# A change to a kernel

A Trainium2 kernel in raw Bass. Each change is traced through the code before it is run; then its result is given, and at the end why.

## The inputs

The reference program's inputs, by name, type and shape:

~~~text
x: float32 [32, 128, 128]
ctx_1024: float32 [32, 128, 128]
L0_xattn_Wq: float32 [128, 128]
L0_xattn_Wk: float32 [128, 128]
L0_xattn_Wv: float32 [128, 128]
L0_xattn_Wo: float32 [128, 128]
L0_ffn_norm_weight: float32 [128]
L0_ffn_router_w: float32 [8, 128]
L0_ffn_sw1: float32 [128, 512]
L0_ffn_sb1: float32 [512]
L0_ffn_sw2: float32 [512, 128]
L0_ffn_sb2: float32 [128]
L0_ffn_ew1: float32 [8, 128, 512]
L0_ffn_eb1: float32 [8, 512]
L0_ffn_ew2: float32 [8, 512, 128]
L0_ffn_eb2: float32 [8, 128]
L1_xattn_w_q: float32 [128, 128]
L1_xattn_w_k: float32 [128, 128]
L1_xattn_w_v: float32 [128, 128]
L1_xattn_w_o: float32 [128, 128]
L1_ffn_Wg: float32 [8, 128]
L1_ffn_ln_scale: float32 [8, 128]
L1_ffn_ln_bias: float32 [8, 128]
L1_ffn_W1: float32 [8, 128, 32]
L1_ffn_b1: float32 [8, 32]
L1_ffn_W2: float32 [8, 32, 128]
L1_ffn_b2: float32 [8, 128]
~~~

## The kernel

This version passes the check below. Parts that the changes do not touch are left out, as marked.

~~~python
from contextlib import ExitStack
import numpy as np
import concourse.bass as bass
from concourse import mybir
P = 128
B = 32
H, D = 16, 8
BLK = 8
GB = 4
G = B // GB
GT = GB * P
E0, HID = 8, 512
NE = E0 + 1
HB = HID // P
# ... lines 15 to 18 left out
WARM = 10
# ... lines 20 to 29 left out
HALF = B // 2
HBLK = (2 * HALF * P + E0 * (P - 1)) // P
# ... lines 32 to 45 left out
def wait(eng, sem, value):
    if not (isinstance(value, int) and value <= 0):
        eng.wait_ge(sem, value)
# ... lines 49 to 55 left out
class Kernel:
# ... lines 57 to 69 left out
    def sems(self, prefix, names):
        return {n: self.sem(f"{prefix}_{n}") for n in names.split()}
# ... lines 72 to 86 left out
            self.ident16 = self.sb("ident16", [P, P], BF16)
# ... lines 88 to 95 left out
            self.half = self.sb("half", [P, 8])
# ... lines 97 to 104 left out
    def consts(self):
# ... lines 106 to 108 left out
        with nc.Block() as block:
            @block.gpsimd
            def _(pool):
# ... lines 112 to 117 left out
                nc.gpsimd.tensor_copy(self.ident16[:], self.ident[:]).then_inc(done, 1)
                nc.gpsimd.tensor_copy(self.iota8[:], ii[:]).then_inc(done, 1)
                nc.gpsimd.memset(self.half[:], -0.5).then_inc(done, 1)
# ... lines 121 to 131 left out
    def transpose_in(self, pe, bank, src, **kw):
        for j in range(GB):
            last = self.nc.tensor.transpose(self.psum[:, bank, j * P:(j + 1) * P], src[:, j * P:(j + 1) * P],
                                            self.ident[:])
        return last
    def attention(self, l):
        nc, ps = self.nc, self.psum
        rope = l == 0
        s = self.sems(f"a{l}", """w_in stats mv veps rstd xn xn_tr c_tr xT cT mm_q mm_k v_mm
            t1_q t2_q rot_q t1_k t2_k rot_k high_q high_k rest_q rest_k mid_q mid_k low_q low_k v_out
            zeroed head_rows head_cols p1 negmax nm_zero split_high split nm_tr nm_out
            p2 exps v_zero v_st pv u_out u_tr den y y_tr yT o_mm x_add routed0 routed""")
        x_in = [self.sem(f"a{l}_x_in{g}") for g in range(G)]
        c_in = [self.sem(f"a{l}_c_in{r}") for r in range(2)]
# ... lines 146 to 155 stand in the diff
            def sb(name, shape, dtype=F32):
                return local.enter_context(nc.sbuf_tensor(f"a{l}_{name}", shape, dtype))
            v_all = sb("v", [P, B, P])
# ... lines 159 to 176 left out
            t2 = [sb(f"t2_{n}", [P, GT]) for n in "qk"] if rope else None
            rot = [sb(f"rot_{n}", [P, GT]) for n in "qk"] if rope else None
# ... lines 179 to 186 left out
            P1_BANK, P2_BANK, A_BANK, B_BANK, PV_BANK, TAIL_BANK = 0, 2, 4, 5, 6, 7
# ... lines 188 to 191 left out
            qk = "qk"
            def four(ap):
                return ap.rearrange("p (b t) -> p b t", b=GB)
# ... lines 195 to 200 stand in the diff
                @block.sync
                def _(sp):
                    def load_c(g):
                        wait(sp, s["c_tr"], g - 1)
                        sp.dma_start(four(self.c_in[:, g % 2]), self.ins["ctx"][:, bass.ts(g, GB)],
# ... lines 206 to 210 left out
                    if rope:
                        sp.dma_start(self.rope_t[:], self.ins["rope"]).then_inc(s["w_in"], 16)
# ... lines 213 to 215 left out
                    if l == 0:
                        for g in range(1, G):
                            sp.dma_start(self.x[:, bass.ts(g, GB)], self.ins["x"][:, bass.ts(g, GB)],
# ... lines 219 to 250 left out
                def _(pool):
# ... lines 252 to 260 left out
                    def gather(b):
                        wait(pool, s["routed"], b - HALF - YG + 1)
# ... lines 263 to 266 left out
                    def inverse_std(g):
# ... lines 268 to 271 left out
                        nc.gpsimd.tensor_tensor(rstd[:, g % 2], veps[:, g % 2], self.half[:, 0:GB], ALU.pow).then_inc(s["rstd"], 1)
                    def rotate(w, g):
                        n = qk[w]
                        pool.wait_ge(s["t1_" + n], g + 1)
                        pool.wait_ge(s["t2_" + n], g + 1)
                        nc.gpsimd.tensor_tensor(rot[w][:], rot[w][:], t2[w][:], ALU.add).then_inc(s["rot_" + n], 1)
                    def remainder(w, g):
# ... lines 279 to 283 left out
                    def low(w, g):
                        n = qk[w]
                        pool.wait_ge(s["mid_" + n], g + 1)
                        nc.gpsimd.tensor_tensor(parts[w][:, g % 2, 2], rest[w][:], parts[w][:, g % 2, 1], ALU.subtract,
                                                ).then_inc(s["low_" + n], 1)
                    def values(b):
                        pool.wait_ge(s["v_out"], b // GB + 1)
                        if b == 0:
                            pool.wait_ge(s["v_st"], 2)
                        wait(pool, s["pv"], 2 * (b - 1))
# ... lines 294 to 329 left out
                def _(act):
                    def copy_c(g):
                        act.wait_ge(s["c_tr"], g + 1)
                        wait(act, s["v_mm"], g - 1)
                        wait(act, s["mm_k"], (2 if rope else 1) * (g - 1))
                        nc.scalar.activation(self.cT[:, g % 2], ps[:, B_BANK], ACT.Copy).then_inc(s["cT"], 1)
                    def copy_x(g):
                        act.wait_ge(s["xn_tr"], g + 1)
                        wait(act, s["mm_q"], (2 if rope else 1) * (g - 1))
                        nc.scalar.activation(self.xT[:, g % 2], ps[:, B_BANK], ACT.Copy).then_inc(s["xT"], 1)
                    def copy_v(g):
                        act.wait_ge(s["v_mm"], g + 1)
                        nc.scalar.activation(v_all[:, bass.ts(g, GB)], four(ps[:, B_BANK]), ACT.Copy).then_inc(s["v_out"], 1)
                    def high(w, g):
                        n = qk[w]
                        act.wait_ge(s[("rot_" if rope else "mm_") + n], g + 1)
                        if g >= 2:
                            slot, turns = ring(g - 2)
                            act.wait_ge(stacked[slot], 16 * STACKS * turns)
                        nc.scalar.activation(parts[w][:, g % 2, 0], rot[w][:] if rope else ps[:, A_BANK],
                                             ACT.Copy).then_inc(s["high_" + n], 1)
                    def middle(w, g):
                        n = qk[w]
                        act.wait_ge(s["rest_" + n], g + 1)
# ... lines 354 to 363 stand in the diff
                        wait(act, s["u_tr"], b)
                        nc.scalar.activation(u[:].rearrange("p a t -> p (a t)"), ps[:, PV_BANK, 0:2 * P], ACT.Copy,
                                             ).then_inc(s["u_out"], 1)
# ... lines 367 to 381 left out
                    for t in range(FIRST, B + 3):
                        for w, offset in ((1, K_AT), (0, Q_AT)):
                            g = at(t, offset + HIGH_AT[w])
                            if g is not None:
                                high(w, g)
# ... lines 387 to 396 stand in the diff
                            exp(1, t - 2)
                        for piece, offset in ((copy_c, C_AT), (copy_v, V_AT), (copy_x, X_AT)):
                            g = at(t, offset)
                            if g is not None:
# ... lines 401 to 404 left out
                        if l == 0 and t >= 0 and t % GB == 1 and t < B:
                            rows = self.xs[:].rearrange("(c p) d -> p c d", p=P)
                            act.dma_start(rows[:, bass.ts(t // GB, n)], self.zeros[:].unsqueeze(1).to_broadcast([P, n, P]),
# ... lines 408 to 410 left out
                    if l == 1:
                        self.ffn1_act(act, B_BANK, A_BANK, P1_BANK, PV_BANK)
                @block.vector
                def _(dve):
                    def head_columns(slot):
                        if l == 0:
                            dve.wait_ge(s["head_rows"], 3)
                        for par in range(2):
                            rows = k_stack[STACK_ROWS:P, par, slot].rearrange("p (b j t) -> p b j t", b=BLK, j=GB)
                            nc.vector.tensor_copy(rows, self.head_rows[STACK_ROWS:P, par].unsqueeze(2).to_broadcast(
                                [P - STACK_ROWS, BLK, GB, P])).then_inc(s["zeroed"], 1)
                    def routed(b):
                        dve.wait_ge(gathered[b % YG], 32 * ((b - HALF) // YG + 1))
                        nc.vector.scalar_tensor_tensor(self.x[:, b], yg[:, b % YG, 0], self.gates[:, b, 0:1],
                                                       self.x[:, b], ALU.mult, ALU.add).then_inc(s["routed0"], 1)
                    def routed_second(b):
                        dve.wait_ge(s["routed0"], b - HALF + 1)
                        nc.vector.scalar_tensor_tensor(self.x[:, b], yg[:, b % YG, 1], self.gates[:, b, 1:2],
                                                       self.x[:, b], ALU.mult, ALU.add).then_inc(s["routed"], 1)
                    def statistics(g, j):
                        b = GB * g + j
                        if l == 0:
                            dve.wait_ge(x_in[g], 16)
                        elif b >= HALF:
                            routed(b)
                            routed_second(b)
                            dve.wait_ge(s["routed"], b - HALF + 1)
                        nc.vector.bn_stats(bn[:, g % 2, j], self.x[:, b]).then_inc(s["stats"], 1)
                        dve.wait_ge(s["stats"], b + 1)
                        wait(dve, s["rstd"], g - 1)
                        wait(dve, s["xn"], 2 * (g - 1))
                        nc.vector.bn_aggr(mv[:, g % 2, j], bn[:, g % 2, j]).then_inc(s["mv"], 1)
# ... lines 443 to 450 left out
                    def rotate(w, g):
                        n = qk[w]
                        dve.wait_ge(s["mm_" + n], 2 * g + 1)
                        wait(dve, s["high_" + n], g)
                        wait(dve, s["rest_" + n], g)
                        nc.vector.tensor_tensor(four(rot[w][:]), four(ps[:, A_BANK]), cos4, ALU.mult,
                                                ).then_inc(s["t1_" + n], 1)
                    def rotate_swapped(w, g):
                        n = qk[w]
                        dve.wait_ge(s["mm_" + n], 2 * g + 2)
                        wait(dve, s["rot_" + n], g)
                        nc.vector.tensor_tensor(four(t2[w][:]), four(ps[:, A_BANK]), sin4, ALU.mult,
                                                ).then_inc(s["t2_" + n], 1)
                    def remainder(w, g):
# ... lines 465 to 469 left out
                    def maxima(b, unit):
                        dve.wait_ge(s["p1"], 4 * b + unit + 1)
                        if unit == 0:
                            wait(dve, s["split"], b - 1)
                        nc.vector.tensor_reduce(negmax[:, b % 2, :, 2 * unit:2 * unit + 2].rearrange("p n b -> p b n"),
                                                ps[:, P1_BANK + unit % 2].rearrange("p (b n t) -> p b n t", b=2, n=2),
# ... lines 476 to 489 left out
                    if rope:
# ... lines 491 to 493 left out
                    for t in range(FIRST, B + 4):
                        for j in range(GB):
                            g = at(t, STAT_AT + j)
                            if g is not None:
                                statistics(g, j)
                        for half in range(2):
                            g = at(t, NORM_AT + half)
                            if g is not None:
# ... lines 502 to 512 stand in the diff
                            maxima(t, 0)
                            maxima(t, 1)
# ... lines 515 to 528 left out
                    if l == 1:
                        first_statistics(2)
                        self.ffn1_dve(dve, s["x_add"], A_BANK, P2_BANK, TAIL_BANK)
                @block.tensor
                def _(pe):
                    def a_free(t):
                        for w, offset in ((1, K_AT), (0, Q_AT)):
                            g = at(t, offset)
                            if g is not None:
                                pe.wait_ge(s[("t1_" if rope else "rest_") + qk[w]], g + 1)
                            g = at(t, offset + 1)
                            if rope and g is not None:
# ... lines 541 to 552 left out
                    def product(w, g, swapped):
                        pe.wait_ge(s[("xT", "cT")[w]], g + 1)
                        nc.tensor.matmul(ps[:, A_BANK], weights[w][swapped], (self.xT, self.cT)[w][:, g % 2],
                                         start=True, stop=True).then_inc(s["mm_" + qk[w]], 1)
                    def product_v(g):
                        pe.wait_ge(s["cT"], g + 1)
                        for j in range(GB):
                            last = nc.tensor.matmul(ps[:, B_BANK, bass.ts(j, P)], self.cT[:, g % 2, bass.ts(j, P)], w_v,
# ... lines 561 to 565 left out
                    def k_cols(b, blk, rows, par):
                        c0 = blk * GT + b % GB * P
                        return k_stack[0:rows, par, b // GB % SLOTS, c0:c0 + P]
                    def p1(b, unit):
                        wait(pe, s["negmax"], 4 * b + unit - 1)
                        for j in range(2):
                            blk = 2 * unit + j
                            last = nc.tensor.matmul(ps[:, P1_BANK + unit % 2, 2 * j * P:2 * (j + 1) * P],
                                                    q_cols(b, blk, STACK_ROWS), k_cols(b, blk, STACK_ROWS, slice(0, 2)),
                                                    start=True, stop=True)
# ... lines 576 to 586 stand in the diff
                        if half == 0:
                            pe.wait_ge(s["v_st"], b + 3)
                            wait(pe, s["u_out"], b)
                            if b + 1 < B:
                                pe.wait_ge(s["nm_out"], b + 2)
                        pe.wait_ge(s["exps"], 2 * b + half + 1)
                        for par in range(2):
                            for j in range(4):
                                c0 = (V_HALF - D - 1) * par + V_COLS * (4 * half + j)
                                last = nc.tensor.matmul(ps[32 * j:32 * j + V_COLS, PV_BANK, bass.ts(half, P)],
                                                        v_st[:, b % 2, c0:c0 + V_COLS], pt[:, half, par, j],
                                                        start=par == 0, stop=par == 1, tile_position=(0, 32 * j))
                        last.then_inc(s["pv"], 1)
                    def transpose_nm(b):
                        pe.wait_ge(s["split"], b + 1)
                        wait(pe, s["u_out"], b - 1)
                        nc.tensor.transpose(nm_psum, nm_cols[:, b % 2], self.ident16[:]).then_inc(s["nm_tr"], 1)
# ... lines 604 to 607 left out
                    def transpose_u(b):
# ... lines 609 to 612 left out
                        for n in range(2):
                            last = nc.tensor.transpose(ps[:, TAIL_BANK, bass.ts(n, P)], u[:, n], self.ident[:])
# ... lines 615 to 618 left out
                    for t in range(FIRST, B + 4):
                        if t == -12:
                            pe.wait_ge(s["w_in"], 32 if rope else 16)
                        if t < 0:
                            for n in range(WARM):
                                nc.tensor.matmul(ps[:, TAIL_BANK, bass.ts(n % GB, P)], self.ident16[:], self.ident16[:],
# ... lines 625 to 627 left out
                        for w, offset in ((1, K_AT), (0, Q_AT)):
                            for swapped in range(2 if rope else 1):
                                g = at(t, offset + swapped)
                                if g is not None:
# ... lines 632 to 644 stand in the diff
                            if t % GB == 0:
                                slot, turns = ring(t // GB)
                                pe.wait_ge(stacked[slot], 16 * STACKS * turns)
# ... lines 648 to 651 left out
                        for piece, offset in ((transpose_c, C_AT), (product_v, V_AT), (transpose_x, X_AT)):
                            g = at(t, offset)
                            if g is not None:
# ... lines 655 to 664 left out
                        if 0 <= t - 2 < B:
                            pv(t - 2, 0)
                        if 0 <= t - 3 < B:
                            transpose_y(t - 3)
                    if l == 1:
                        self.ffn1_pe(pe, s, B_BANK, A_BANK, P1_BANK, P2_BANK, PV_BANK, TAIL_BANK)
    def ffn0(self):
        nc, ps = self.nc, self.psum
# ... lines 673 to 681 left out
        UP_BANK, OUT_BANK, T_BANK, XT_BANK, PFX_BANK = 0, 4, 5, 6, 7
        U_BANKS, H_BANKS, X_BANKS, A_BANKS = (0, 1), (2, 3), (5, 6), (4, 7)
# ... lines 684 to 688 left out
        xT, outT = self.temp[:, 0:2], self.temp[:, 2]
        with ExitStack() as local:
# ... lines 691 to 729 left out
            after = sb("after", [1, HSLOT, E0 - 1], BF16)
# ... lines 731 to 755 left out
            with nc.Block() as block:
                @block.sync
                def _(sp):
                    for dst, name in ((b1[:], "f0_b1"), (b2[:], "f0_b2"), (rw[:], "f0_rw"), (nw[:], "f0_nw")):
                        sp.dma_start(dst, self.ins[name]).then_inc(s["small_in"], 16)
                    sp.dma_start(b_src[NE * HB:], self.ins["f0_b2"]).then_inc(s["b2_rows"], 16)
                    for n, e in enumerate(order):
                        if n == 2:
                            sp.wait_ge(s["b_low"], 1)
                            for part in range(3):
                                sp.dma_start(s_rows[part:part + 1], b_parts[E0 * HB:NE * HB, part]).then_inc(s["s_rows"], 16)
# ... lines 767 to 782 left out
                    for c in range(NCHUNK):
                        if c % HCHUNK == 0:
                            sp.wait_ge(self.scattered[c // HCHUNK], 16 * 2 * HALF)
# ... lines 786 to 788 left out
                        if c + CHUNKS_IN < NCHUNK:
                            if (c + CHUNKS_IN) // HCHUNK == 1:
                                sp.wait_ge(self.scattered[1], 16 * 2 * HALF)
# ... lines 792 to 795 left out
                        sp.wait_ge(s["by"], end)
# ... lines 797 to 800 left out
                def _(pool):
# ... lines 802 to 847 left out
                    for b in range(HALF):
# ... lines 849 to 856 left out
                    for b in range(HALF, B):
                        scatter(b)
                    pool.wait_ge(s["by"], 1)
# ... lines 860 to 865 stand in the diff
                                                    ).then_inc(gathered[b // GB], 16)
                @block.scalar
                def _(act):
                    def copy_xT(g):
                        act.wait_ge(s["xn_tr"], g + 1)
                        wait(act, s["logit_mm"], g - 1)
                        wait(act, s["x_lo"], g - 1)
                        nc.scalar.activation(xT[:, g % 2], ps[:, XT_BANKS[g]], ACT.Copy, scale=nw[:, 0:1]
                                             ).then_inc(s["xT"], 1)
                        act.wait_ge(s["xT"], g + 1)
                        nc.scalar.activation(x_hi[:, g], xT[:, g % 2], ACT.Copy).then_inc(s["x_hi"], 1)
                    def split_weights(n, k):
                        act.wait_ge(experts_in[n % 2], 32 * (n // 2 + 1))
                        nc.scalar.activation(w_halves(order[n], k, 0), w_raw(n % 2, order[n], k), ACT.Copy,
                                             ).then_inc(s["w_hi"], 1)
                    def high(g, hb):
                        act.wait_ge(s["up"], HB * g + hb + 1)
                        wait(act, s["down"], HB * (g - 1) + hb + 1)
                        nc.scalar.activation(h_hi[:, hb], ps[:, UP_BANK + hb], ACT.Relu).then_inc(s["h_hi"], 1)
                    def copy_out(g):
                        act.wait_ge(s["down"], HB * (g + 1))
# ... lines 887 to 891 left out
                    nc.scalar.activation(b_src[0:NE * HB], ps[0:NE * HB, PFX_BANK, 0:P], ACT.Copy).then_inc(s["b1_out"], 1)
                    act.wait_ge(s["b2_tr"], 1)
                    nc.scalar.activation(b2s[:], ps[:, PFX_BANK, P + SH:P + SH + 1], ACT.Copy).then_inc(s["b2_out"], 1)
                    def probabilities(h):
                        act.wait_ge(s["logit_mm"], G // 2 * (h + 1))
# ... lines 897 to 910 stand in the diff
                        split_weights(g + 1, 0)
                        if g + 1 < G:
                            high(g + 1, 1)
                            high(g + 1, 2)
                        copy_out(g)
# ... lines 916 to 924 stand in the diff
                            act.wait_ge(s["bx_tr"], k + 1)
                            if k < 2:
                                act.wait_ge(s["up"], HB * G)
# ... lines 928 to 930 left out
                        if 0 <= k - 1 < NBLK:
                            n = k - 1
                            act.wait_ge(s["bup"], n + 1)
                            if n < 2:
                                act.wait_ge(s["h_lo"], HB * G)
                            wait(act, s["bh_tr"], n - 1)
                            nc.scalar.activation(hid[:, n % 2], ps[:, U_BANKS[n % 2]], ACT.Relu).then_inc(s["brelu"], 1)
                        if 0 <= k - 2 < NBLK:
                            n = k - 2
                            act.wait_ge(s["bh_tr"], n + 1)
                            if n < 2:
                                act.wait_ge(s["down"], HB * G)
# ... lines 943 to 945 left out
                def _(dve):
                    def statistics(g):
                        for j in range(GB):
                            last = nc.vector.bn_stats(bn[:, g % 2, j], self.x[:, GB * g + j])
                        last.then_inc(s["stats"], 1)
                        dve.wait_ge(s["stats"], g + 1)
                        for j in range(GB):
                            last = nc.vector.bn_aggr(mv[:, GB * g + j], bn[:, g % 2, j])
                        last.then_inc(s["mv"], 1)
# ... lines 955 to 962 left out
                    def split_weights(n, k):
                        dve.wait_ge(s["w_hi"], 2 * n + k + 1)
                        nc.vector.tensor_tensor(w_halves(order[n], k, 1), w_raw(n % 2, order[n], k),
                                                w_halves(order[n], k, 0), ALU.subtract).then_inc(s["w_lo"], 1)
# ... lines 967 to 992 left out
                    def route(h):
# ... lines 994 to 1017 left out
                    def places(h):
                        n = E0 * HALF
                        small0, pos0 = 9 * h, 7 * h
                        dve.wait_ge(s["prefix"], h + 1)
# ... lines 1022 to 1026 left out
                        nc.vector.tensor_copy(cnt_end, by_e[:, :, HALF - 1]).then_inc(s["small"], 1)
# ... lines 1028 to 1063 left out
                    def block_experts(h):
                        nc.vector.tensor_tensor(after[:], starts[:].unsqueeze(2).to_broadcast([1, HSLOT, E0 - 1]),
                                                inc[0:1, 0:E0 - 1].unsqueeze(1).to_broadcast([1, HSLOT, E0 - 1]),
                                                ALU.is_ge).then_inc(s["block_of"], 1)
                        dve.wait_ge(s["block_of"], 3 * h + 1)
                        nc.vector.tensor_reduce(blockf[:], after[:], AX, ALU.add).then_inc(s["block_of"], 1)
                        dve.wait_ge(s["block_of"], 3 * h + 2)
                        nc.vector.tensor_copy(block_of[:, HSLOT * h:HSLOT * (h + 1)], blockf[:]).then_inc(s["block_of"], 1)
                    def low(g, hb):
                        dve.wait_ge(s["h_hi"], HB * g + hb + 1)
                        wait(dve, s["down"], HB * (g - 1) + hb + 1)
                        nc.vector.scalar_tensor_tensor(h_lo[:, hb], ps[:, UP_BANK + hb], 0.0, h_hi[:, hb].bitcast(F32),
                                                       ALU.max, ALU.subtract).then_inc(s["h_lo"], 1)
                    def accumulate(g):
                        dve.wait_ge(s["out_tr"], g + 1)
                        nc.vector.tensor_tensor(self.x[:, bass.ts(g, GB)],
                                                ps[:, T_BANK].rearrange("p (j n) -> p j n", j=GB),
                                                self.x[:, bass.ts(g, GB)], ALU.add).then_inc(s["acc"], 1)
                    statistics(0)
                    statistics(1)
                    split_biases()
                    for g in range(G // 2):
# ... lines 1086 to 1118 stand in the diff
                    accumulate(G - 1)
                    def add_first(b):
                        dve.wait_ge(gathered[b // GB], 16 * 2 * GB)
                        nc.vector.scalar_tensor_tensor(self.x[:, b], yg[0][:, b], self.gates[:, b, 0:1],
                                                       self.x[:, b], ALU.mult, ALU.add).then_inc(s["add0"], 1)
                    def add_second(b):
# ... lines 1125 to 1131 stand in the diff
                                add_first(b)
                            if k == ADD_AT[b] + 1:
                                add_second(b)
# ... lines 1135 to 1146 left out
                        if 0 <= k - 3 < NBLK:
# ... lines 1148 to 1151 left out
                            nc.vector.tensor_reduce(y_out[:, slot_of(n) % (CHUNK * CHUNKS_OUT)],
                                                    ps[:, A_BANKS[n % 2], 0:2 * P].rearrange("p (h n) -> p n h", h=2),
                                                    AX, ALU.add).then_inc(s["by"], 1)
                @block.tensor
                def _(pe):
                    def transposes(g):
                        pe.wait_ge(s["xn"], g + 1)
                        wait(pe, s["xT"], g - 1 if g <= G // 2 else g)
                        for j in range(GB):
                            last = nc.tensor.transpose(ps[:, XT_BANKS[g], bass.ts(j, P)], xn[:, GB * g + j],
                                                       self.ident[:])
                        last.then_inc(s["xn_tr"], 1)
                    def logits(g):
                        pe.wait_ge(s["xT"], g + 1)
                        if g == 0:
                            pe.wait_ge(s["b2_out"], 1)
                        if g == G // 2:
                            pe.wait_ge(s["prob"], 1)
                            pe.wait_ge(s["slot"], 1)
                        for j in range(GB):
                            c = LOGIT_COL + (GB * g + j) * E0
                            last = nc.tensor.matmul(ps[:, PFX_BANK, c:c + E0],
                                                    xT[:, g % 2, bass.ts(j, P)], rw[:], start=True, stop=True)
                        last.then_inc(s["logit_mm"], 1)
# ... lines 1176 to 1182 left out
                    def up(g, hb):
                        pe.wait_ge(s["x_lo"], g + 1)
                        pe.wait_ge(s["w_lo"], 1)
                        pe.wait_ge(s["s_rows"], 16 * 3)
                        pe.wait_ge(s["tri"], 1)
                        wait(pe, s["h_lo"], HB * (g - 1) + hb + 1)
                        bank = ps[:, UP_BANK + hb]
                        nc.tensor.matmul(bank, s_rows[:, bass.ts(hb, P)], ones, start=True, stop=False)
                        exact(bank, ws_hi[:, 0, bass.ts(hb, P)], ws_lo[:, 0, bass.ts(hb, P)],
                              x_hi[:, g], x_lo[:, g], False, True).then_inc(s["up"], 1)
                    def down(g, hb):
# ... lines 1194 to 1196 left out
                        pe.wait_ge(s["h_lo"], HB * g + hb + 1)
                        exact(ps[:, OUT_BANK], ws_hi[:, 1, bass.ts(hb, P)], ws_lo[:, 1, bass.ts(hb, P)], h_hi[:, hb],
                              h_lo[:, hb], hb == 0, hb == HB - 1).then_inc(s["down"], 1)
                    def transpose_out(g):
                        pe.wait_ge(s["out_copy"], g + 1)
                        wait(pe, s["acc"], g)
                        for j in range(GB):
                            last = nc.tensor.transpose(ps[:, T_BANK, bass.ts(j, P)], outT[:, bass.ts(j, P)], self.ident[:])
                        last.then_inc(s["out_tr"], 1)
                    def prefix(h):
                        pe.wait_ge(s["mask"], h + 1)
                        pe.wait_ge(s["tri"], 3)
                        mask_cols = mask[:, h].rearrange("p e b -> p (e b)")
                        n = E0 * HALF
# ... lines 1211 to 1242 stand in the diff
                        slot = slot_of(k)
                        if k < 2:
                            pe.wait_ge(s["acc"], G)
# ... lines 1246 to 1251 left out
                    def block_up(k):
                        slot = slot_of(k)
                        if k == HBLK:
                            pe.wait_ge(s["block_of"], 6)
                        e = experts[k] = pe.value_load(block_of[0:1, slot:slot + 1], min_val=0, max_val=E0 - 1)
                        bank = ps[:, U_BANKS[k % 2]]
                        wait(pe, s["brelu"], k - 1)
                        nc.tensor.matmul(bank, sel3[:], b1_rows[:, e], start=True, stop=False)
                        pe.wait_ge(s["bx_hi"], k + 1)
                        nc.tensor.matmul(bank, x_hi[:, k % 2, 0:P], w[:, e, W1_HI:W1_HI + HID], start=False, stop=False)
                        nc.tensor.matmul(bank, x_hi[:, k % 2, 0:P], w[:, e, W1_LO:W1_LO + HID], start=False, stop=False)
                        pe.wait_ge(s["bx_lo"], k + 1)
                        nc.tensor.matmul(bank, x_lo[:, k % 2, 0:P], w[:, e, W1_HI:W1_HI + HID], start=False, stop=True,
                                         ).then_inc(s["bup"], 1)
                    def hidden_transpose(k):
                        pe.wait_ge(s["brelu"], k + 1)
                        wait(pe, s["bh_lo"], k - 1)
                        for hb in range(HB):
                            last = nc.tensor.transpose(ps[:, H_BANKS[k % 2], bass.ts(hb, P)],
                                                       hid[:, k % 2, bass.ts(hb, P)], self.ident[:])
                        last.then_inc(s["bh_tr"], 1)
                    def block_down(k):
                        e = experts.pop(k)
                        bank = ps[:, A_BANKS[k % 2]]
                        pe.wait_ge(s["bh_hi"], k + 1)
                        wait(pe, s["by"], k - 1)
# ... lines 1278 to 1326 left out
        f.xT = sb("f1_xT", [P, 2, GT])
# ... lines 1328 to 1341 left out
    def ffn1_store(self, sp):
        f = self.f1
        for g in range(G):
            sp.wait_ge(f.s["out"], g + 1)
            sp.dma_start(self.out[:, bass.ts(g, GB)], self.x[:, bass.ts(g, GB)]).then_inc(f.out_dma[g % 2], 16)
# ... lines 1347 to 1356 left out
    def ffn1_weights_dve(self, dve, bank):
        nc, ps, f = self.nc, self.psum, self.f1
# ... lines 1359 to 1366 left out
        nc.vector.tensor_tensor(f.b1e[:], ps[:, bank, 0:NB1], f.b1[:], ALU.add).then_inc(f.s["bias"], 1)
# ... lines 1368 to 1372 left out
        nc, ps, f = self.nc, self.psum, self.f1
# ... lines 1374 to 1395 left out
    def ffn1_act(self, act, XT_BANK, GATE_BANK, UP_BANK, DOWN_BANK):
        nc, ps, f = self.nc, self.psum, self.f1
        def copy_xT(g):
            act.wait_ge(f.s["xh_tr"], g + 1)
            wait(act, f.s["up"], NB1 * (g - 1))
            nc.scalar.activation(f.xT[:, g % 2], ps[:, XT_BANK], ACT.Copy).then_inc(f.s["xT"], 1)
# ... lines 1402 to 1410 left out
        def gelu(g):
            act.wait_ge(f.s["bias"], 1)
            wait(act, f.s["hm"], NB1 * (g - 1))
            for blk in range(NB1):
                act.wait_ge(f.s["up"], NB1 * g + blk + 1)
# ... lines 1416 to 1426 left out
    def ffn1_norms(self, dve, x_add):
        nc, f = self.nc, self.f1
        def statistics(g):
            dve.wait_ge(x_add, GB * (g + 1))
            for j in range(GB):
                last = nc.vector.bn_stats(f.bn[:, g % 2, j], self.x[:, GB * g + j])
            last.then_inc(f.s["stats"], 1)
            dve.wait_ge(f.s["stats"], g + 1)
            wait(dve, f.s["rstd"], g - 1)
            wait(dve, f.s["xh"], g - 1)
            for j in range(GB):
                last = nc.vector.bn_aggr(f.mv[:, g % 2, j], f.bn[:, g % 2, j])
            last.then_inc(f.s["mv"], 1)
# ... lines 1440 to 1448 left out
    def ffn1_dve(self, dve, x_add, GATE_BANK, SPREAD_BANK, BACK_BANK):
        nc, ps, f = self.nc, self.psum, self.f1
        statistics, norm = self.ffn1_norms(dve, x_add)
        logit = ps[:, GATE_BANK, 0:GB * E1].rearrange("p (j e) -> p j e", j=GB)
        def route(g):
# ... lines 1454 to 1475 left out
        def add_x(g):
            dve.wait_ge(f.s["back"], g + 1)
            nc.vector.tensor_tensor(self.x[:, bass.ts(g, GB)], ps[:, BACK_BANK].rearrange("p (j n) -> p j n", j=GB),
                                    self.x[:, bass.ts(g, GB)], ALU.add).then_inc(f.s["out"], 1)
        dve.wait_ge(f.s["ranked"], 1)
        for t in range(1, G + 2):
            if t >= 2:
                gated(t - 2)
            if t - 1 < G:
                route(t - 1)
            if t + 2 < G:
                statistics(t + 2)
# ... lines 1488 to 1491 left out
    def ffn1_pe(self, pe, a, XT_BANK, GATE_BANK, UP_BANK, SPREAD_BANK, DOWN_BANK, BACK_BANK):
        nc, ps, f = self.nc, self.psum, self.f1
# ... lines 1494 to 1508 stand in the diff
                                        start=True, stop=True)
            last.then_inc(f.s["logit_mm"], 1)
        def up(g):
            if g == 0:
                pe.wait_ge(f.s["w_folded"], 1)
                pe.wait_ge(a["negmax"], 4 * B)
            for blk in range(NB1):
                wait(pe, f.s["gelu"], NB1 * (g - 1) + blk + 1)
                nc.tensor.matmul(ps[:, UP_BANK + blk], f.w1s[:, 4 * blk:4 * blk + 4].rearrange("p e h -> p (e h)"),
                                 f.xT[:, g % 2], start=True, stop=True).then_inc(f.s["up"], 1)
        def transpose_mask(g):
            pe.wait_ge(f.s["mask"], g + 1)
            for j in range(GB):
                last = nc.tensor.transpose(ps[0:4 * E1, GATE_BANK].bitcast(BF16)[:, GT + j * P:GT + (j + 1) * P],
                                           f.mask[:, j].rearrange("p n e -> p (n e)"), self.ident16[:])
            last.then_inc(f.s["mask_tr"], 1)
        def spread(g):
            if g == 0:
                pe.wait_ge(f.s["expand"], 2)
                pe.wait_ge(a["exps"], 2 * B)
            pe.wait_ge(f.s["maskT"], g + 1)
            wait(pe, f.s["hm"], NB1 * g)
            for blk in range(NB1):
                last = nc.tensor.matmul(ps[:, SPREAD_BANK + blk], f.expand_rows[:, bass.ts(blk, P)], f.maskT[:],
# ... lines 1533 to 1618 left out
~~~

## The check

Each version is built for the chip and then run in the instruction-level simulator with its race detector on. The run must end, and the outputs must be finite and agree with the reference within bounds. A version can fail by a data race, a semaphore race, a deadlock, NaN or inf, wrong values, a read of memory that it has not written, or a refusal by the build. The simulator fills memory that was never written with NaN and refuses most reads of bytes that still belong to an earlier tile.

## Change 1, to the kernel above

~~~diff
--- before.py
+++ after.py
@@ -146,10 +146,11 @@
         stacked = [self.sem(f"a{l}_stacked{r}") for r in range(SLOTS)]
         gathered = [self.sem(f"a{l}_gathered{r}") for r in range(YG)]
         cleared = [self.sem(f"a{l}_cleared{r}") for r in range(SLOTS)]
-        C_AT, V_AT, K_AT, Q_AT, X_AT = (-4, -1, -2, 0, -2) if rope else (-4, -1, -3, 2, 1)
+        C_AT, V_AT, K_AT, Q_AT, X_AT = (-4, -1, -2, 0, -2) if rope else (-4, -1, -2, 4, 2)
         STAT_AT, NORM_AT = (-9, -4) if rope else (-6, -1)
-        HIGH_AT = (2, 2) if rope else (0, 0)
-        MID_AT = (3, 3) if rope else (1, 3)
+        HIGH_AT = (2, 2) if rope else (1, 1)
+        MID_AT = (3, 3) if rope else (2, 2)
+        LATE = 20 if rope else 24
         GATHER = 20
         FIRST = -17
         with ExitStack() as local:
@@ -195,6 +196,8 @@
             def at(t, offset, first=0):
                 g, j = (t - offset) // GB + 2, (t - offset) % GB
                 return g if j == first and 0 <= g < G else None
+            def p2_bank(b, half):
+                return A_BANK if b >= LATE and half == 1 else P2_BANK
             def ring(g):
                 return g % SLOTS, g // SLOTS + 1
             with nc.Block() as block:
@@ -354,10 +357,11 @@
                         nc.scalar.activation(parts[w][:, g % 2, 1], rest[w][:], ACT.Copy).then_inc(s["mid_" + n], 1)
                     def exp(unit, b):
                         n = 2 * b + unit
+                        bank = p2_bank(b, unit)
                         act.wait_ge(s["p2"], n + 1)
                         wait(act, s["pv"], n - 1)
                         nc.scalar.activation(pt[:, unit].rearrange("p a b t -> p (a b t)"),
-                                             ps[:, P2_BANK:P2_BANK + 2].rearrange("p a n -> p (a n)"),
+                                             ps[:, bank:bank + 2].rearrange("p a n -> p (a n)"),
                                              ACT.Exp, scale=SCALE).then_inc(s["exps"], 1)
                     def copy_u(b):
                         act.wait_ge(s["pv"], 2 * b + 2)
@@ -387,10 +391,13 @@
                             g = at(t, offset + MID_AT[w])
                             if g is not None:
                                 middle(w, g)
-                        if 0 <= t - 3 < B:
+                        late = t - 2 >= LATE
+                        if not late and 0 <= t - 3 < B:
                             copy_u(t - 3)
                         if 0 <= t - 2 < B:
                             exp(0, t - 2)
+                        if late and 0 <= t - 3 < B:
+                            copy_u(t - 3)
                         if 0 <= t - 1 < B:
                             copy_nm(t - 1)
                         if 0 <= t - 2 < B:
@@ -502,11 +509,11 @@
                                 norm(g, half)
                         for w, offset in ((1, K_AT), (0, Q_AT)):
                             g = at(t, offset)
+                            if rope and g is not None:
+                                rotate(w, g)
+                            g = at(t, offset + 1)
                             if g is not None:
-                                (rotate if rope else remainder)(w, g)
-                            g = at(t, offset + 1)
-                            if rope and g is not None:
-                                rotate_swapped(w, g)
+                                (rotate_swapped if rope else remainder)(w, g)
                         if 0 <= t - 4 < B:
                             add_x(t - 4)
                         if 0 <= t < B:
@@ -576,11 +583,18 @@
                         last.then_inc(s["p1"], 1)
                     def p2(b, half):
                         pe.wait_ge(s["nm_out"], b + 1)
-                        wait(pe, s["exps"], 2 * b + half)
+                        if b < LATE or (b == LATE and half == 0):
+                            wait(pe, s["exps"], 2 * b + half)
+                        elif b == LATE:
+                            pe.wait_ge(s["t2_q" if rope else "rest_q"], G)
+                            pe.wait_ge(s["xT"], G)
+                            pe.wait_ge(s["v_out"], G)
+                        else:
+                            pe.wait_ge(s["exps"], 2 * b + half - 1)
                         for par in range(2):
                             for j in range(4):
                                 blk = 4 * half + j
-                                last = nc.tensor.matmul(ps[:, P2_BANK + par, bass.ts(j, P)],
+                                last = nc.tensor.matmul(ps[:, p2_bank(b, half) + par, bass.ts(j, P)],
                                                         k_cols(b, blk, P, par), q_cols(b, blk, P), start=True, stop=True)
                         last.then_inc(s["p2"], 1)
                     def pv(b, half):
@@ -632,13 +646,16 @@
                                     for back in range(1, GB):
                                         a_free(t - back)
                                     product(w, g, swapped)
-                        if 0 <= t - 3 < B:
+                        late = t - 2 > LATE
+                        if not late and 0 <= t - 3 < B:
                             pv(t - 3, 1)
                         if 0 <= t - 2 < B:
                             if t == 2:
                                 pe.wait_ge(s["zeroed"], 3)
                                 pe.wait_ge(s["head_cols"], 16 * (SLOTS - 1))
                             p2(t - 2, 0)
+                        if late and 0 <= t - 3 < B:
+                            pv(t - 3, 1)
                         if 0 <= t - 4 < B:
                             output(t - 4)
                         if 0 <= t < B:
@@ -860,6 +877,7 @@
                     for r in range(CHUNKS_OUT):
                         pool.wait_ge(stored[r], 16 * len(range(r, HCHUNK, CHUNKS_OUT)))
                     for b in range(HALF):
+                        pool.wait_ge(s["by"], HBLK + 3 + 3 * b // 2)
                         for n in range(2):
                             pool.indirect_dma_start(yg[n][:, b], None, self.ys[0:HBLK * P],
                                                     bass.IndirectOffsetOnAxis(self.slots[:, b, n:n + 1], 0),
@@ -897,14 +915,17 @@
                         c = LOGIT_COL + E0 * HALF * h
                         nc.scalar.activation(prob[:, tiles[h]].rearrange("p b e -> p (b e)"), ps[:, PFX_BANK, c:c + E0 * HALF],
                                              ACT.Sigmoid).then_inc(s["prob"], 1)
-                    for g in range(G // 2):
-                        copy_xT(g)
-                        if g == 1:
-                            split_weights(0, 0)
-                            split_weights(0, 1)
+                    copy_xT(0)
+                    split_weights(0, 0)
+                    split_weights(0, 1)
+                    copy_xT(1)
+                    copy_xT(2)
+                    copy_xT(3)
+                    high(0, 0)
+                    high(0, 1)
                     probabilities(0)
-                    for hb in range(HB):
-                        high(0, hb)
+                    high(0, 2)
+                    high(0, 3)
                     for g in range(G):
                         if g + 1 < G:
                             high(g + 1, 0)
@@ -916,9 +937,9 @@
                         if g + 1 < G:
                             high(g + 1, 3)
                         split_weights(g + 1, 1)
-                        if g < G // 2:
-                            copy_xT(G // 2 + g)
-                        if g == G // 2:
+                        if 0 < g <= G // 2:
+                            copy_xT(G // 2 + g - 1)
+                        if g == G // 2 + 1:
                             probabilities(1)
                     for k in range(NBLK + 2):
                         if k < NBLK:
@@ -1086,33 +1107,35 @@
                         norm(g)
                         if g + 2 < G // 2:
                             statistics(g + 2)
-                    split_weights(0, 0)
-                    split_weights(0, 1)
-                    route(0)
-                    statistics(4)
-                    places(0)
+                        if g == 1:
+                            split_weights(0, 0)
+                            split_weights(0, 1)
                     for hb in range(HB):
                         low(0, hb)
+                    route(0)
+                    for hb in range(HB):
+                        low(1, hb)
+                    places(0)
+                    statistics(4)
+                    block_experts(0)
                     for g in range(G):
-                        if g + 1 < G:
-                            low(g + 1, 0)
-                            low(g + 1, 1)
+                        if g > 0:
+                            accumulate(g - 1)
                         split_weights(g + 1, 0)
                         if g < G // 2:
                             norm(4 + g)
-                        if g + 1 < G:
-                            low(g + 1, 2)
-                            low(g + 1, 3)
+                        if g + 2 < G:
+                            low(g + 2, 0)
+                            low(g + 2, 1)
                         split_weights(g + 1, 1)
-                        if g > 0:
-                            accumulate(g - 1)
+                        if g + 2 < G:
+                            low(g + 2, 2)
+                            low(g + 2, 3)
                         if g < 3:
                             statistics(5 + g)
-                        if g == 0:
-                            block_experts(0)
-                        if g == 4:
+                        if g == 5:
                             route(1)
-                        if g == 5:
+                        if g == 6:
                             places(1)
                             block_experts(1)
                             gates()
@@ -1125,7 +1148,7 @@
                         dve.wait_ge(s["add0"], b + 1)
                         nc.vector.scalar_tensor_tensor(self.x[:, b], yg[1][:, b], self.gates[:, b, 1:2],
                                                        self.x[:, b], ALU.mult, ALU.add).then_inc(s["add1"], 1)
-                    ADD_AT = [HBLK + 14 + 3 * b // 2 for b in range(HALF)]
+                    ADD_AT = [HBLK + 14 + 6 * (b // GB) + b % GB for b in range(HALF)]
                     for k in range(NBLK + 3):
                         for b in range(HALF):
                             if k == ADD_AT[b]:
@@ -1211,32 +1234,48 @@
                         nc.tensor.matmul(ps[:, PFX_BANK, 0:n], tri[:], mask_cols, start=True, stop=True)
                         nc.tensor.matmul(ps[:, PFX_BANK, n:2 * n], ones16[:], mask_cols, start=True, stop=True,
                                          ).then_inc(s["prefix"], 1)
+                    def warm():
+                        for n in range(WARM):
+                            nc.tensor.matmul(ps[:, UP_BANK + 3, bass.ts(n % GB, P)], self.ident16[:], self.ident16[:],
+                                             start=True, stop=True)
+                    for _ in range(4):
+                        warm()
                     pe.wait_ge(s["small_in"], 64)
                     nc.tensor.transpose(ps[0:NE * HB, PFX_BANK, 0:P], b1[:], self.ident[:]).then_inc(s["b1_tr"], 1)
                     pe.wait_ge(s["b1_out"], 1)
                     nc.tensor.transpose(ps[:, PFX_BANK, P:P + NE], b2[:], self.ident[0:NE, 0:NE]).then_inc(s["b2_tr"], 1)
                     transposes(0)
-                    for g in range(G // 2):
-                        if g + 1 < G // 2:
-                            transposes(g + 1)
-                        logits(g)
-                    for hb in range(HB):
-                        up(0, hb)
-                    prefix(0)
-                    pe.wait_ge(s["xT"], G // 2)
+                    warm()
+                    transposes(1)
+                    logits(0)
+                    warm()
+                    transposes(2)
+                    logits(1)
+                    warm()
+                    transposes(3)
+                    up(0, 0)
+                    up(0, 1)
+                    logits(2)
+                    logits(3)
+                    up(0, 2)
+                    up(0, 3)
                     for g in range(G):
                         for hb in range(HB):
+                            if hb == 0 and g == 0:
+                                pe.wait_ge(s["xT"], G // 2)
                             down(g, hb)
                             if g + 1 < G:
                                 up(g + 1, hb)
                             if hb == 0 and g > 0:
                                 transpose_out(g - 1)
-                            if hb == 1 and g < G // 2:
-                                transposes(G // 2 + g)
                             if hb == 1 and 0 < g <= G // 2:
-                                logits(G // 2 + g - 1)
-                            if hb == 1 and g == 5:
-                                prefix(1)
+                                transposes(G // 2 + g - 1)
+                            if hb == 1 and 1 < g <= G // 2 + 1:
+                                logits(G // 2 + g - 2)
+                        if g == 0:
+                            prefix(0)
+                        if g == G // 2 + 2:
+                            prefix(1)
                     transpose_out(G - 1)
                     experts = {}
                     def block_transpose(k):
@@ -1494,15 +1533,13 @@
         def transposes(g):
             pe.wait_ge(f.s["xh"], g + 1)
             if g == 0:
-                pe.wait_ge(a["xT"], G)
-                pe.wait_ge(a["v_out"], G)
+                pe.wait_ge(a["exps"], 2 * B)
             wait(pe, f.s["xT"], g)
             self.transpose_in(pe, XT_BANK, f.xh[:, g % 2]).then_inc(f.s["xh_tr"], 1)
         def logits(g):
             pe.wait_ge(f.s["xT"], g + 1)
             if g == 0:
-                pe.wait_ge(a["rest_q"], G)
-                pe.wait_ge(a["rest_k"], G)
+                pe.wait_ge(a["exps"], 2 * B)
             wait(pe, f.s["maskT"], g)
             for j in range(GB):
                 last = nc.tensor.matmul(ps[:, GATE_BANK, j * E1:(j + 1) * E1], f.xT[:, g % 2, bass.ts(j, P)], f.wg[:],
~~~

### Trace

1. Hunks in order.
 - `C_AT..MID_AT`, `LATE`: layer 1 moves K (-3 to -2), Q (2 to 4), X (1 to 2), and the high and middle steps. `LATE` is 20 or 24.
 - `p2_bank`: half 1 of late tiles goes to `A_BANK` (banks 4, 5 = A, B).
 - `exp`: reads that bank pair.
 - ACT loop: late `copy_u` follows `exp(0)`.
 - DVE loop: layer 1 `remainder` runs one step later.
 - `p2`: new waits. PE loop: late `pv(.,1)` follows `p2(.,0)`.
 - Pool in ffn0: a `by` wait before each gather.
 - ffn0 ACT, DVE and PE orders change; `warm` writes bank 3; `ADD_AT` changes.
 - ffn1: first waits on banks B and A become `exps` 2B.

2. Layer 1 times from `at`: K(g) at 4g-10, Q(g) at 4g-4, C(g) at 4g-12, V(g) at 4g-9, X(g) at 4g-6. B-bank order over a period is C, X, V. With the old X at 4g-7 it was also C, X, V, with the same group differences (C(g+1) and V(g) precede X(g)). Counts placed by order are therefore unaffected.

3. Can a product overwrite bank 4 too early? `a_free` looks back 1 to 3 steps.
 - K at t mod 4 = 2 and Q at 0 are two apart, so Q(6) at 20 waits `rest_k` 8 from K(7) at 18.
 - K(0) at -10 and K(1) at -6 are four apart and uncovered. K(1) waits `cT` 2. ACT reaches `copy_c(1)` at t=-8 after `middle(1,0)` in that same step (MID 2), which waited `rest_k` 1. Closed.
 - Q(6) at 20 and Q(7) at 24 are four apart. DVE does `remainder` of Q(6) at 21, before `maxima(21)`. PE passed `p1(23,.)`, which waits `negmax` of later tiles, so the read is over. The ACT read precedes the remainder, because `rest` is formed from the high part; its own wait stands in left-out lines 465 to 469.

4. Late score banks, layer 1, b=24 at t=26.
 - `p2(24,0)` waits `exps` 48, the last reader of banks 2 and 3.
 - `p2(24,1)` waits `rest_q` 8 (DVE at 25), `xT` 8 (ACT at 22) and `v_out` 8: all readers of banks 4 and 5 are finished.
 - For b=25, half 0 waits `exps` 49 = exp(0,24); half 1 waits 50 = exp(1,24).
 - For b=31, the values are 61 and 62. Each is exactly that bank pair's last reader.
 - Layer 0, LATE 20: Q(7) at 20, swapped at 21, `t2_q` 8 at DVE step 21, `p2(20,1)` at 22. The K readings were waited before Q(7). No bank conflict follows.
 `exp` still waits `pv` n-1, which is `pv(b-1,unit)`, so `pt` holds.

5. Does the swapped order lock?
 - t=26: PE is still early (24 > 24 is false), ACT is late. PE runs `pv(23,1)`, then `p2(24,0)`; ACT runs `exp(0,24)`, then `copy_u(23)`.
 - t=27: `p2(25,0)` needs `exps` 49, made at 26. `exp(0,25)` needs `pv` 49 = `pv(24,0)`, issued at 26. Then `pv(24,1)`, `copy_u(24)`, and `pv(25,0)` with `u_out` 25. No cycle.
 - `transpose_nm` waits `u_out` b-1 and likely comes after the late `pv(.,1)`; its call stands in left-out lines.

6. Stack turnover in layer 1: `high` of K(g) at 4g-9 waits for the stack of g-2, whose Q middle is now at 4g-10, one ACT step earlier. The producer precedes the consumer. The Pool and SP positions are in left-out lines.

7. ffn0 start.
 - PE: transposes 0, 1, logits 0, transposes 2, logits 1, transposes 3, `up(0,0)`, `up(0,1)`, logits 2, 3, `up(0,2)`, `up(0,3)`.
 - ACT: `copy_xT(3)` needs `logit_mm` 2, which comes before any `up`. `high(0,0)` and `high(0,1)` need `up` 1 and 2; `probabilities(0)` needs `logit_mm` 4; `high(0,2)` follows. The orders agree.
 - `warm` reads `ident16`, written in `consts`, and writes bank 3, later taken by `up(0,3)` on the same engine. `XT_BANKS` is left out, so its distance from banks 0, 1 and 3 rests on an unseen line.

8. DVE: low(0), `route(0)`, low(1), `places(0)`. low(1,3) needs `up(1,3)`, which needs `h_lo` 4 and `down(0,3)`, but not low(1). `prefix(0)` comes after that on PE and needs the mask of the earlier `route(0)`. `places(0)` then passes. `block_experts(0)` still counts `block_of` 1, 2, 3.

9. Middle trip g=1.
 - PE `down(1,0)` has `h_lo` 5. `transposes(4)` needs `xn` 5 from `norm(4)` in DVE trip 0, before low(2,0).
 - low(2,1) needs ACT `high(2,1)`, after `split_weights(2,0)`, whose raw slot 0 was released by both splits of n=0.
 - `copy_xT(4)` is at ACT g=1, logits(4) at PE g=2 behind `slot` 1, and `up(4)` at g=3.
 - Last: logits(7) at g=5, `probabilities(1)` at ACT g=5, `route(1)` after low(7,3), whose `up` is in PE g=6; `prefix(1)` follows g=6, and `places(1)` is in DVE g=6. No cycle.
 - `accumulate(g-1)` precedes the wait `acc` g of `transpose_out(g)`.
 - `x_lo` and `scale` producers are left out. `statistics(5)` now waits behind low(2,3), which needs `x_lo` 3; the order of those two steps is unseen.

10. Gather: HBLK = 5112//128 = 39. Group q's last gather waits `by` 42+(12q+9)//2 = 46+6q. Its first add is at k = 53+6q, when DVE has issued 50+6q reductions. The last add is at 74, the second at 75. The wait for 128 on each group semaphore is the full count of eight DMAs, which the Trainium skill's DMA page requires. This closes.

11. ffn1: `exps` 64 covers the last reads of banks 4 and 5; `xT`, `v_out` and `rest_q` were waited at b=24, and `rest_k` 8 at t=20. Its other bank users keep their waits.

12. The riskiest new access is `p2(24,1)` into banks 4 and 5, closed by the three waits on G and afterwards by `exps` 2b+half-1. What remains is the unseen Pool order in ffn0 and `XT_BANKS`. No printed line fails; a clean run is the forecast.

Verdict before the run: it passes the check (chance of passing: 77 in 100).

### Result

The version passed the check. It also gave the right result on a Trainium2 chip.

## Why change 1 passed

A near version deadlocked:

~~~text
DeadlockException: Deadlock detected!
simulate(): machine quiescent with 15 timeline(s) still parked — deadlock:
  Core 0: ACT waits for PE, PE waits for DVE, DVE waits for ACT.
  Core 0: ACT is stuck at I-5433 (EventSemaphore, just before kernel.py:902): f0_up (Sem226) is 13 and must be >= 14. PE I-7728 (Matmult, kernel.py:1202) would add 1, but comes 13 instructions after I-7711, where PE is stuck; 18 more instructions would add to it.
  Core 0: PE is stuck at I-7711 (Matmult, kernel.py:1227): f0_acc (Sem232) is 0 and must be >= 1. DVE I-6473 (TensorTensor, kernel.py:1100) would add 1, but comes 7 instructions after I-6462, where DVE is stuck; 7 more instructions would add to it.
[cut]
~~~

From that version to this one:

~~~diff
--- before.py
+++ after.py
@@ -1120,4 +1120,6 @@
                     block_experts(0)
                     for g in range(G):
+                        if g > 0:
+                            accumulate(g - 1)
                         split_weights(g + 1, 0)
                         if g < G // 2:
@@ -1130,11 +1132,9 @@
                             low(g + 2, 2)
                             low(g + 2, 3)
-                        if g > 0:
-                            accumulate(g - 1)
                         if g < 3:
                             statistics(5 + g)
-                        if g == 4:
+                        if g == 5:
                             route(1)
-                        if g == 5:
+                        if g == 6:
                             places(1)
                             block_experts(1)
@@ -1275,5 +1275,5 @@
                         if g == 0:
                             prefix(0)
-                        if g == G // 2 + 1:
+                        if g == G // 2 + 2:
                             prefix(1)
                     transpose_out(G - 1)
~~~

The order most easily broken is in ffn0, where DVE now runs `low(g + 2, ...)` two groups ahead. PE trip 2 issues `down(2,0)`, `up(3,0)`, `transpose_out(1)`, `down(2,1)`, `up(3,1)`. `transpose_out(1)` has `wait(pe, s["acc"], g)`, so `acc` must be 1, which `accumulate(0)` gives.

In the near version `accumulate(g - 1)` stood after `low(g + 2, 3)`, so in DVE trip 1 `accumulate(0)` came after all of `low(3, ...)`. The message shows PE stuck at `f0_acc` 0, needing 1, and ACT at `f0_up` 13, needing 14. That 14 is 4·3+1+1, the wait of `high(3,1)`. The DVE line is cut; likely it is `low(3,1)` waiting for `h_hi` 14. Its rise needs `up(3,1)`, which stands behind `transpose_out(1)`.

Here `if g > 0: accumulate(g - 1)` opens the trip. `accumulate(0)` needs `out_tr` 1 from `transpose_out(0)` in PE trip 1. Before it stand `down(1,0)` and `up(2,0)`, both needing `h_lo` 5, given by `low(1,0)` before the loop. The copy comes from ACT trip 0. The cycle is gone. The rule comes from the code and the message: on in-order queues a producer must not stand behind work that needs its consumer to have passed.

The trace in hindsight. Step 9 decided it with "`accumulate(g-1)` precedes the wait `acc` g of `transpose_out(g)`". That is the right pair, but the step did not say that `low(g+2,1)` needs an `up` behind that same transpose, so the position before the lows went unexplained; step 12 ranked `p2(24,1)` as riskiest instead. The recounts hold: `exps` 49, 50, 61 and 62, `HBLK` 39, 46+6q, 53+6q, and adds at 74 and 75. Steps 3, 5, 6, 7 and 9 leaned on left-out lines: the high/remainder order, the place of `transpose_nm`, the Pool and SP order, `XT_BANKS`, and the `x_lo` and `scale` producers. The pass settles these for the simulator, and the correct chip result shows no harm there.

To carry over. When a change makes one engine run further ahead in a software pipeline, check for every release it gives (here `acc`) that the release stands before the first look-ahead wait whose producer is queued behind the instruction needing that release.
